# A change to a kernel

A Trainium2 kernel in Tile for eight cores. Each change is traced through the code before it is run; then its result is given, and at the end why.

## The inputs

From the reference program:

~~~python
kernel_name = 'mk_adaln_d1_jaxref_r8_b50e1b'
_drawn_inputs = setup_float32
def setup_float32(seed: int=0):
    np.random.seed(seed)
    _w = jnp.asarray
    def _L0_attn_setup():
        import jax, jax.numpy as jnp
        import numpy as np
        import math
        EPS_LN = 1e-05
        SCALE = 16.0
        def layer_norm(x, g):
            mean = jnp.mean(x, axis=-1, keepdims=True)
            var = jnp.var(x, axis=-1, keepdims=True)
            return (x - mean) * jax.lax.rsqrt(var + EPS_LN) * g
        def l2norm(t):
            n = jnp.linalg.norm(t, axis=-1, keepdims=True)
            return t / jnp.maximum(n, 1e-12)
        key = jax.random.key(0)
        ks = jax.random.split(key, 4)
        b, n, dim, h, dh = (4, 256, 128, 8, 64)
        inner = h * dh
        x = jax.random.normal(ks[0], (b, n, dim), dtype=jnp.float32)
        Wq = jax.random.normal(ks[1], (dim, inner), dtype=jnp.float32) * dim ** (-0.5)
        Wkv = jax.random.normal(ks[2], (dim, 2 * dh), dtype=jnp.float32) * dim ** (-0.5)
        Wout = jax.random.normal(ks[3], (inner, dim), dtype=jnp.float32) * inner ** (-0.5)
        norm_g = jnp.ones((dim,), dtype=jnp.float32)
        out_norm_g = jnp.ones((dim,), dtype=jnp.float32)
        return {'x': x, 'norm_g': norm_g, 'Wq': Wq, 'Wkv': Wkv, 'Wout': Wout, 'out_norm_g': out_norm_g}
    _L0_attn_in = _L0_attn_setup()
    def _L0_ffn_setup():
        import jax, jax.numpy as jnp
        import numpy as np
        B, T, D, E = (4, 128, 128, 8)
        HD = 4 * D
        key = jax.random.key(0)
        k1, k2, k3, k4 = jax.random.split(key, 4)
        std = 0.5 * D ** (-0.5)
        bound = 3.0 ** 0.5 * std
        x = jax.random.normal(k1, (B, T, D), dtype=jnp.float32)
        router_w = jax.random.normal(k2, (E, D), dtype=jnp.float32) * 0.02
        expert_fc = jax.random.uniform(k3, (E, D, HD), dtype=jnp.float32, minval=-bound, maxval=bound)
        expert_proj = jax.random.normal(k4, (E, D, HD), dtype=jnp.float32) * 0.02
        return {'x': x, 'router_w': router_w, 'expert_fc': expert_fc, 'expert_proj': expert_proj}
    _L0_ffn_in = _L0_ffn_setup()
    _L0_c = _w((lambda *s: np.random.randn(*s).astype(np.float32) * 0.05)(8, 128))
    _L0_wmod = _w((lambda *s: np.random.randn(*s).astype(np.float32) * 0.05)(128, 6 * 128) * 128 ** (-0.5))
    _d = {'L0_attn_x': _L0_attn_in['x'], 'L0_attn_norm_g': _L0_attn_in['norm_g'], 'L0_attn_Wq': _L0_attn_in['Wq'], 'L0_attn_Wkv': _L0_attn_in['Wkv'], 'L0_attn_Wout': _L0_attn_in['Wout'], 'L0_attn_out_norm_g': _L0_attn_in['out_norm_g'], 'L0_ffn_router_w': _L0_ffn_in['router_w'], 'L0_ffn_expert_fc': _L0_ffn_in['expert_fc'], 'L0_ffn_expert_proj': _L0_ffn_in['expert_proj'], 'L0_c': _L0_c, 'L0_wmod': _L0_wmod}
    _x0 = _d['L0_attn_x']
    _d['L0_attn_x'] = jax.random.normal(jax.random.fold_in(jax.random.key(0), 1), (8, 1024, 128), dtype=_x0.dtype)
    del _x0
    return _d
def setup_float32(seed=0):
    import zlib
    import numpy as np
    out = dict(_drawn_inputs(seed))
    spreads = {'L0_attn_norm_g': (1.0, 0.2), 'L0_attn_out_norm_g': (1.0, 0.2)}
    factors = {}
    for name, (base, spread) in spreads.items():
        noise = np.random.default_rng([zlib.crc32(name.encode()), seed]).standard_normal(out[name].shape)
        drawn = base * np.exp(spread * noise) if base else spread * noise
        out[name] = jnp.asarray(drawn.astype(out[name].dtype))
    for name, factor in factors.items():
        out[name] = (out[name] * factor).astype(out[name].dtype)
    return out
def setup_inputs():
    return {k: jnp.asarray(v).astype(jnp.bfloat16) for k, v in setup_float32(0).items()}
~~~

## The kernel

This version passes the check below. Parts that the changes do not touch are left out, as marked.

~~~python
import math
from collections import deque
from contextlib import ExitStack
import ml_dtypes
import numpy as np
from concourse import mybir
BF = mybir.dt.bfloat16
F32 = mybir.dt.float32
I16 = mybir.dt.int16
I32 = mybir.dt.int32
ACT = mybir.ActivationFunctionType
ALU = mybir.AluOpType
# ... lines 13 to 16 left out
NB = 4
CAP = 64
# ... lines 19 to 22 left out
def _consts():
    ident = np.eye(128, dtype=np.float32)
    upper = np.triu(np.ones((128, 128), np.float32))
    center = ident - 1.0 / 128.0
# ... lines 27 to 32 left out
    a = np.concatenate([ident, center, upper, sel, rev, part1, pad], axis=1)
    return a.astype(ml_dtypes.bfloat16)
class Handle:
    slot = None
# ... lines 37 to 51 stand in the diff
        self.ev[name] = Handle("dma", time)
    def place(self, task):
        op, prev = task[3], task[4]
        deps = ([prev] if prev is not None else []) if op.deps is None else op.deps
        deps = [self.ev.get(d) if isinstance(d, str) else d for d in deps]
        if None in deps:
            return None
        slot = 0.0
        if op.alloc:
            n, rel = self.pools[op.alloc]
            if len(rel) >= n:
                if rel[len(rel) - n] is None:
                    return None
# ... lines 65 to 70 stand in the diff
        return best
    def run(self):
        live = []
        while True:
            for task in self.tasks:
                task[3] = next(task[2], None)
                if task[3] is not None:
                    live.append(task)
            self.tasks = []
            if not live:
                return
            live.sort(key=lambda k: (k[0], k[1]))
# ... lines 83 to 96 stand in the diff
                rel.append(None)
            for f in op.free:
                p, i = (self.ev[f] if isinstance(f, str) else f).slot
                self.pools[p][1][i] = h.end
            if op.sig:
                self.ev[op.sig] = h
# ... lines 103 to 107 left out
def dv(n, ptr=0, mode=1):
    return 0.07 + n / (960.0 * mode) + 0.06 * ptr
def ac_(n, ap=0):
    return 0.07 + n / 1200.0 + 0.093 * ap
def pe(cols, mm=1, sw=0):
    return max(cols / 2000.0, 0.028 * mm) + 0.11 * sw
def po(n):
    return 0.1 + n * 0.002
def kernel(tc, ins, outs):
# ... lines 117 to 119 left out
    table = nc.inline_tensor(_consts(), name="ctab")
    itable = nc.inline_tensor(np.tile(np.arange(1, 513, dtype=np.int16), (128, 1)), name="itab")
    V, S, G, T = nc.vector, nc.scalar, nc.gpsimd, nc.tensor
# ... lines 123 to 133 stand in the diff
            return ps_m.tile(shape, dt, name="m", tag="m")
        ccol = const("ccol", [128, 1])
        nc.sync.dma_start(out=ccol[:], in_=c[:, :].rearrange("o d -> d o"))
# ... lines 137 to 141 left out
        cons = const("cons", [128, 396])
        nc.sync.dma_start(out=cons[:], in_=table[:, :])
        ident, center, upper = cons[:, 0:128], cons[:, 128:256], cons[:, 256:384]
        sel = cons[:, 384:386]
        rev = cons[:, 386:394]
        part1 = cons[:, 394:395]
        gcol = const("gcol", [128, 1])
        nc.sync.dma_start(out=gcol[:], in_=ins["L0_attn_norm_g"][:].rearrange("(d o) -> d o", o=1))
        w0 = const("w0", [128, 640])
# ... lines 151 to 158 left out
        wout = const("wout", [128, 4, 128])
# ... lines 160 to 173 left out
        es.enter_context(tc.manual_schedule(engines={ET.PE, ET.Activation, ET.DVE, ET.Pool}))
        S.preload_act_table_set("natural_log_exp_and_others")
        order.t["A"] = 1.5
# ... lines 177 to 180 left out
        ones = const("ones", [128, 128])
        G.memset(ones[:], 1.0)
        vA = const("vA", [128, 8, 65])
        G.memset(vA[:, :, 64:65], 1.0)
        def small(name, shape, dt=F32):
            return st.tile(shape, dt, name=name)
        def evac(dst, src, eng):
            if eng == "A":
# ... lines 189 to 199 stand in the diff
        dn = const("dn", [128, 8], F32)
        alph = const("alph", [128, 8], F32)
        rsall = const("rsall", [128, NB, 4, 4], F32)
        rkall = const("rkall", [128, 8])
        a2c, s2c = const("a2c", [128, 1], F32), const("s2c", [128, 1], F32)
        gag, gbf = const("gag", [128, 128]), const("gbf", [128, 128])
        woc = const("woc", [128, 4, 128])
        pjT = const("pjT", [128, 4, 8, 128])
        rT = const("rT", [128, 8])
        partf = const("partf", [128, 1], F32)
        def first_weights():
            cl = small("cl", [128, 1])
            yield Op("V", dv(1), ["ccol"])
# ... lines 213 to 215 left out
            S.activation(ce[:], cl[:], ACT.Exp, scale=-1.0)
            yield Op("V", 0.35, sig="chi")
# ... lines 218 to 220 left out
            V.tensor_tensor(chi[:], cr[:], ccol[:], ALU.mult)
            V.scalar_tensor_tensor(clo[:], cr[:], ccol[:], chi[:], ALU.mult, ALU.subtract)
            h = yield Op("P", 0.15, ["chi", "wm1"], alloc="m")
            mcol = mt([128, 2])
# ... lines 225 to 227 left out
                T.matmul(mcol[:, i : i + 1], w, clo[:], start=False, stop=True)
            yield Op("V", 0.35, [h, "cons", "wm1"], free=[h], sig="silu")
            acol = small("acol", [128, 1])
# ... lines 231 to 280 stand in the diff
            tp = mt([128, 2, 128], BF)
            for i in range(2):
                T.transpose(tp[:, i, :], z[:, i, :], ident)
            yield Op("V", dv(256), free=[h], sig=f"zT{g}")
            V.tensor_copy(zT[:, f0 : f0 + 2, :], tp[:])
        def keys(g):
# ... lines 287 to 299 stand in the diff
            yield Op("V", dv(256) + dv(128) + 2 * dv(2), sig=f"dn{g}")
            V.tensor_reduce(ss[:], sq[:, :, 0:128], AX.X, ALU.add)
            V.tensor_reduce(kn[:], sq[:, :, 128:192], AX.X, ALU.add)
# ... lines 303 to 314 stand in the diff
                kr[:].unsqueeze(2).unsqueeze(3).broadcast_to([128, 2, 2, 64]),
                ALU.mult,
            )
            h = yield Op("P", pe(256, 2), [e2], alloc="m")
            tk = mt([128, 2, 128], BF)
            for i in range(2):
                T.transpose(tk[:, i, :], kh[:, i, :, :].rearrange("p a d -> p (a d)"), ident)
            if lead:
                yield Op("A", ac_(256), [h], free=[h], sig=f"kT{g}")
            else:
                yield Op("V", dv(256), [h], free=[h], sig=f"kT{g}")
            evac(kT[:, fs, :], tk[:], "A" if lead else "V")
        def vals(g, kv, kv_h):
            fs = slice(2 * g, 2 * g + 2)
            yield Op("A", 0.2, [f"dn{g}"])
            S.activation(alph[:, fs], dn[:, fs], ACT.Ln)
            S.activation(alph[:, fs], alph[:, fs], ACT.Exp, scale=-0.5)
            yield Op("V", dv(128), free=[kv_h], sig=f"vA{g}")
            V.tensor_tensor(
                vA[:, fs, 0:64], kv[:, :, 192:256], alph[:, fs].unsqueeze(2).broadcast_to([128, 2, 64]), ALU.mult
            )
        def queries(b, pairs, lead):
            np_ = len(pairs)
            p0 = pairs[0]
# ... lines 339 to 349 stand in the diff
            sq = const(f"sq{b % 2}{p0}", [128, np_, 256])
            if lead:
# ... lines 352 to 358 stand in the diff
                e = yield Op("G", po(256 * np_), [f])
                G.tensor_tensor(sq[:], q_s[:], q_s[:], ALU.mult)
            h = yield Op("P", pe(0, 2 * np_), [e], alloc="m")
            n2 = mt([128, 2, 2 * np_])
            for i in range(np_):
                for t in range(2):
                    T.matmul(n2[:, t, 2 * i : 2 * i + 2], sq[:, i, 128 * t : 128 * t + 128], sel, start=True, stop=True)
            nq = small(f"nq{b}{p0}", [128, 2, 2 * np_])
            yield Op("V", dv(4 * np_), [h, f"dn{b}"], free=[h])
            V.scalar_tensor_tensor(
                nq[:],
                dn[:, f0 : f0 + 2].unsqueeze(2).broadcast_to([128, 2, 2 * np_]),
# ... lines 371 to 387 stand in the diff
                order.ev[f"qT{b}{p}"] = order.ev[f"qT{b}{p0}"]
            V.tensor_tensor(
# ... lines 390 to 396 stand in the diff
                T.matmul(mp[:, 128 * i : 128 * i + 128], clo[:].broadcast_to([128, 128]), wmod[:, o : o + 128], start=False, stop=True)
            for i, o in enumerate((384, 512)):
                T.matmul(mp[:, 256 + i : 257 + i], wmod[:, o : o + 128], chi[:], start=True, stop=False)
                T.matmul(mp[:, 256 + i : 257 + i], wmod[:, o : o + 128], clo[:], start=False, stop=True)
            sg = const("sg", [128, 256], F32)
            mg = const("mg", [128, 256], F32)
            yield Op("V", 0.8)
            V.tensor_scalar(a2c[:], mp[:, 257:258], 1.0, None, ALU.add)
            V.tensor_copy(s2c[:], mp[:, 256:257])
            V.tensor_scalar(sg[:], mp[:, 0:256], 0.0, 2.0, ALU.is_ge, ALU.mult)
            yield Op("V", dv(256), free=[h])
            V.scalar_tensor_tensor(mg[:], sg[:], -1.0, mp[:, 0:256], ALU.add, ALU.mult)
            yield Op("V", 2 * dv(128) + dv(256))
            V.tensor_scalar(mg[:], mg[:], 0.25, None, ALU.max)
            V.scalar_tensor_tensor(gbf[:], sg[:, 128:256], -1.0, mg[:, 128:256], ALU.add, ALU.mult)
            V.scalar_tensor_tensor(mg[:, 0:128], sg[:, 0:128], -1.0, mg[:, 0:128], ALU.add, ALU.mult)
            yield Op("V", dv(128), ["og"], sig="gates")
# ... lines 414 to 429 stand in the diff
            V.tensor_copy(rT[:], rp[:])
            for cc in range(4):
                h = yield Op("P", pe(512, 4), ["wpj"], alloc="m")
                pp = mt([128, 8, 128], BF)
                for e in range(4):
                    T.transpose(pp[:, e, :], wpj0[:, e, 128 * cc : 128 * cc + 128], ident)
                yield Op("P", pe(512, 4))
                for e in range(4, 8):
                    T.transpose(pp[:, e, :], wpj0[:, e, 128 * cc : 128 * cc + 128], ident)
                for q in range(2):
                    yield Op("V", dv(512), [h, "gates"], free=[h] if q else (), sig=f"pj{cc}")
                    V.tensor_tensor(
                        pjT[:, cc, 4 * q : 4 * q + 4, :], pp[:, 4 * q : 4 * q + 4, :],
                        gbf[:].unsqueeze(1).broadcast_to([128, 4, 128]), ALU.mult,
                    )
        units = [(b, p, j) for b in range(NB) for p in range(4) for j in range(4)]
        lead_units = [(0, p, j) for j in range(4) for p in (0, 1)]
        seq = lead_units + [u for u in units if u not in lead_units]
        s_t, pts, o_t = {}, {}, {}
        ons = [const(f"on{b}", [128, 2, 512]) for b in range(NB)]
# ... lines 450 to 456 stand in the diff
                        rows = slice(64 * a, 64 * a + 64)
                        T.matmul(
                            s[:, a, 256 * jj : 256 * jj + 256], kT[rows, 2 * j + jj, :],
                            qT[rows, p, 256 * b : 256 * b + 256], start=True, stop=True,
                        )
        def exps():
            for u in seq:
                yield Op("A", 0.91, [f"s{u}"], alloc="pt", free=[f"s{u}"], sig=f"e{u}")
                pt = pts[u] = ptp.tile([128, 2, 512], BF, name="pt")
                S.activation(pt[:], s_t.pop(u)[:], ACT.Exp, scale=16.0)
        def values():
# ... lines 468 to 474 stand in the diff
                o, pt = o_t[b, p], pts.pop(u)
                for jj in range(2):
                    for a in range(2):
                        for t in range(2):
                            k = 2 * a + t
                            i0 = 256 * jj + 128 * t
                            T.matmul(
                                o[:, k, :], pt[:, a, i0 : i0 + 128], vA[:, 2 * j + jj, :],
                                start=(j == 0 and jj == 0 and k == 0), stop=(j == 3 and jj == 1),
                                skip_group_check=True,
                            )
        def normed():
            for b in range(NB):
                for p in range(4):
                    yield Op("V", 0.5, [f"pv{(b, p, 3)}"], free=[f"pv{(b, p, 0)}"], sig=f"on{b}{p}")
# ... lines 490 to 501 left out
        def pick(tail, n, aps=0, vp=0, mode=1):
            v = ("V", dv(n, vp, mode))
            return [v, ("A", ac_(n, aps))] if tail else [v]
        def out_t(b):
            tail = b == NB - 1
            pool, key = (ps_s, "s") if tail else (ps_m, "m")
            for p in range(4):
                h = yield Op("P", pe(256, 2), [f"on{b}{p}", f"post{b - 2}"] if b > 1 else [f"on{b}{p}"], alloc="m")
                tp = mt([128, 2, 128], BF)
                for t in range(2):
                    T.transpose(tp[:, t, :], ons[b][:, t, 128 * p : 128 * p + 128], ident)
                h = yield Op(pick(tail and p == 3, 256), 0, free=[h], sig=f"oT{b}{p}")
                evac(oTs[b % 2][:, p, :, :], tp[:], h.eng)
# ... lines 515 to 543 left out
                (V if h.eng == "V" else G).tensor_tensor(dst, rl[:], rl[:], ALU.mult)
        def scatter_t(b, eb, csb, pmT):
            h = yield Op("P", pe(512, 4), [f"sl{b}"], alloc="m")
            sr = mt([128, 2, 128])
            for t in range(2):
                T.matmul(sr[:, t, :], csb[:, t : t + 1].broadcast_to([128, 128]), ident, start=True, stop=False)
                T.matmul(sr[:, t, :], eb[:, t : t + 1].broadcast_to([128, 128]), ident, start=False, stop=True)
            dr = const(f"dr{b % 2}", [128, 256], I16)
            yield Op("V", dv(256, 1), free=[h])
            V.tensor_scalar(dr[:], sr[:].rearrange("k t d -> k (t d)"), partf[:], None, ALU.subtract)
            yield Op("V", 4 * dv(256, 0, 4), sig=f"pmT{b}")
            for s in range(4):
                V.tensor_scalar(pmT[:, s, :], dr[:], 128.0 * s, None, ALU.is_equal)
        def flags():
            lim = small("lim", [128, 64])
            ok = small("ok", [128, 72], BF)
            rs = rsall[:].rearrange("k b p i -> k (b p i)")
            yield Op("V", 0.3, [f"on{NB - 1}3"])
# ... lines 562 to 568 stand in the diff
            bad = small("bad", [128, 72])
            yield Op("V", 0.3, free=[h], sig="flag")
# ... lines 571 to 574 left out
        def send(src, b):
            with tc.collective(replica_groups=[list(range(8))], shared_outs=[every[b][:]], sems=1) as cc:
                (recv,) = cc.sems
                cc.remote_dma_broadcast_einops(every[b][:], src, remote_sem=recv, repeat="R p f -> S p R f")
                cc.wait_inc(recv, 16, acquire=[every[b][:]])
            nc.sync.dma_start(
# ... lines 581 to 586 stand in the diff
            pool, key = (ps_s, "s") if tail else (ps_m, "m")
            oT = oTs[i2]
            def wt(name, shape, dt=BF):
                return const(f"{name}{i2}", shape, dt)
            def alloc(shape, dt=F32):
                return pool.tile(shape, dt, name=key, tag=key)
            deps = [f"oT{b}3", "woc"]
            if b > 1:
                deps.append(f"post{b - 2}")
            h = yield Op("P", pe(1024, 8), deps, alloc=key)
# ... lines 597 to 602 left out
            yield Op("V", 0.56)
            for t in range(2):
# ... lines 605 to 611 stand in the diff
            yield Op("V", 2 * dv(128, 1), deps=None if b else [h, "gates"], free=[h])
            for t in range(2):
                V.scalar_tensor_tensor(xg[:, t, :], op[:, t, :], r[:, t : t + 1], gag[:], ALU.mult, ALU.mult)
            yield Op("V", dv(256, 0, 2) + 0.56)
            V.tensor_tensor(x2[:], xg[:], x_sb[:, 2 * b : 2 * b + 2, :], ALU.add)
            mv2 = small(f"mv2{b}", [128, 2, 2])
            b62 = small(f"b62{b}", [128, 2, 6])
            for t in range(2):
# ... lines 620 to 626 stand in the diff
            for t in range(2):
                V.tensor_scalar(z2[:, t, :], x2[:, t, :], mv2[:, t, 0:1], r2[:, t : t + 1], ALU.subtract, ALU.mult)
            h = yield Op("P", pe(256, 2), alloc=key)
            hp = alloc([128, 2, 128], BF)
            for t in range(2):
                T.transpose(hp[:, t, :], z2[:, t, :], ident)
            h2T = wt("h2T", [128, 2, 128])
            h = yield Op(pick(tail, 256, 2, 2), 0, free=[h])
            if h.eng == "A":
                S.activation(h2T[:], hp[:], ACT.Identity, scale=a2c[:], bias=s2c[:])
            else:
                V.tensor_scalar(h2T[:], hp[:], a2c[:], s2c[:], ALU.mult, ALU.add)
            h = yield Op("P", 0.06, deps=None if b else [h, "rT"], alloc=key)
# ... lines 640 to 659 left out
            csb = rkall[:, 2 * b : 2 * b + 2]
            sl = small(f"sl{i2}", [128, 2])
            yield Op("V", 0.35, free=[h], sig=f"sl{b}")
            V.tensor_scalar(eb[:], m2[:], -float(CAP), 8.0 * CAP, ALU.mult, ALU.add)
            V.tensor_tensor(mc[:], cum[:], oh[:], ALU.mult)
# ... lines 665 to 668 left out
            order.add(prio_post + 0.5, scatter_t(b, eb, csb, pmT))
            if tail:
                order.add(prio_post + 0.6, flags())
            pm = wt("pm", [128, 2, 512])
# ... lines 673 to 714 stand in the diff
                for s in range(4):
                    T.matmul(fo[:, t, :], pmT[:, s, 128 * t : 128 * t + 128], ys[:, s, :], start=(s == 0), stop=(s == 3))
            y = ys_last if tail else wt("y", [128, 256])
            yield Op("V", dv(256), [h, "flag"] if tail else None, free=[h])
            V.tensor_tensor(
                y[:, 0:256], fo[:].rearrange("k t d -> k (t d)"), x2[:].rearrange("k t d -> k (t d)"), ALU.add
# ... lines 721 to 727 stand in the diff
        order.add(-1, queries(0, (0,), True))
        order.add(-0.5, queries(0, (1,), True))
        order.add(0, exps())
# ... lines 731 to 749 stand in the diff
        fi = const("fi", [1, 1], I32)
        V.tensor_scalar(fi[:], fl[:], 0.5, None, ALU.is_gt)
# ... lines 752 to 757 stand in the diff
                    for hd in range(8):
                        p, rows = hd // 2, slice(64 * (hd % 2), 64 * (hd % 2) + 64)
                        s = ps_s.tile([128, 2, 512], F32, name="s")
                        for i in range(2):
                            T.matmul(
                                s[:, i, :], qT[rows, p, 128 * f : 128 * f + 128],
                                kT[rows, 4 * i : 4 * i + 4, :].rearrange("d f t -> d (f t)"), start=True, stop=True,
# ... lines 765 to 767 left out
                        V.tensor_scalar(m[:], m[:], -16.0, None, ALU.mult)
                        pr = const("r_p", [128, 8, 128])
                        S.activation(
                            pr[:].rearrange("k f t -> k (f t)"), s[:].rearrange("k a t -> k (a t)"), ACT.Exp,
                            scale=16.0, bias=m[:],
# ... lines 773 to 804 left out
                    z2 = const("r_z2", [128, 128])
# ... lines 806 to 815 left out
                    V.tensor_tensor(eq[:], eq[:], rev, ALU.mult)
# ... lines 817 to 820 left out
                    for e in range(8):
                        hh = mt([128, 4, 128])
                        for cc in range(4):
                            T.matmul(hh[:, cc, :], wfc[:, e, 128 * cc : 128 * cc + 128], h2T[:], start=True, stop=True)
                        rl = const("r_rl", [128, 4, 128])
                        V.tensor_scalar(rl[:], hh[:], 0.0, None, ALU.max)
                        V.tensor_tensor(rl[:], rl[:], rl[:], ALU.mult)
                        yp = mt([128, 128])
# ... lines 829 to 835 stand in the diff
                send(y[:], b)
~~~

## The check

Each version is built for the chip and then run in the instruction-level simulator with its race detector on. The run must end, and the outputs must be finite and agree with the reference within bounds. A version can fail by a data race, a semaphore race, a deadlock, NaN or inf, wrong values, a read of memory that it has not written, or a refusal by the build. The simulator fills memory that was never written with NaN and refuses most reads of bytes that still belong to an earlier tile. Tile gives a tile its slot at its first write; tiles of one tag take their slots in the order in which the code first writes them, while other ready work may be reordered; a deadlock over slots is found when the kernel is built.

## Change 1, to the kernel above

~~~diff
--- before.py
+++ after.py
@@ -37,15 +37,22 @@
     def __init__(self, eng, end):
         self.eng, self.end = eng, end
 class Op:
-    def __init__(self, eng, dur, deps=None, alloc=None, free=(), sig=None):
+    def __init__(self, eng, dur, deps=None, alloc=None, free=(), sig=None, mode="full"):
+        self.mode = mode
         self.alts = eng if isinstance(eng, list) else [(eng, dur)]
         self.deps, self.alloc, self.free, self.sig = deps, alloc, free, sig
+def rank(q):
+    prio, op = q[1][0], q[1][3]
+    if q[2] == "A" and q[3] < 0.6:
+        return min(prio, -0.2)
+    return min(prio, 1.5) if op.free else prio
 class Order:
     def __init__(self, pools):
         self.t = {"P": 0.0, "A": 0.0, "V": 0.0, "G": 0.0}
         self.pools = {k: (n, []) for k, n in pools.items()}
         self.ev = {}
         self.tasks = []
+        self.mode = "full"
     def add(self, prio, gen):
         self.tasks.append([prio, len(self.tasks), gen, None, None])
     def at(self, name, time):
@@ -65,6 +72,8 @@
                 slot = rel[len(rel) - n] + HOP
         best = None
         for eng, dur in op.alts:
+            if eng == "P" and op.mode != self.mode:
+                dur += 0.11
             s = max([slot, self.t[eng]] + [d.end + (0.0 if d.eng in (eng, "dma") else HOP) for d in deps])
             if best is None or s + dur < best[0] + best[3]:
                 best = (s, task, eng, dur)
@@ -83,14 +92,16 @@
             cands = [q for q in map(self.place, live) if q]
             assert cands, [(k[0], k[3].alts, k[3].deps, k[3].alloc) for k in live]
             best = min(cands, key=lambda q: q[0])
-            for q in cands:
-                if q[2] == best[2] and q[1][0] < best[1][0] and q[0] < best[0] + 0.6 * best[3]:
+            for q in sorted(cands, key=rank):
+                if q[2] == best[2] and rank(q) < rank(best) and q[0] < best[0] + min(0.25, 0.6 * best[3]):
                     best = q
                     break
             start, task, eng, dur = best
             op = task[3]
             h = Handle(eng, start + dur)
             self.t[eng] = h.end
+            if eng == "P":
+                self.mode = op.mode
             if op.alloc:
                 rel = self.pools[op.alloc][1]
                 h.slot = (op.alloc, len(rel))
@@ -123,11 +134,11 @@
     with ExitStack() as es:
         cp = es.enter_context(tc.sbuf_pool(name="const", bufs=1))
         st = es.enter_context(tc.sbuf_pool(name="stat", bufs=1))
-        ptp = es.enter_context(tc.sbuf_pool(name="pt", bufs=8))
+        ptp = es.enter_context(tc.sbuf_pool(name="pt", bufs=16))
         ps_s = es.enter_context(tc.psum_pool(name="ps_s", bufs=2))
         ps_o = es.enter_context(tc.psum_pool(name="ps_o", bufs=1))
         ps_m = es.enter_context(tc.psum_pool(name="ps_m", bufs=3))
-        order = Order({"s": 2, "o": 1, "m": 3, "pt": 8})
+        order = Order({"s": 2, "o": 1, "m": 3, "pt": 16})
         def const(name, shape, dt=BF):
             return cp.tile(shape, dt, name=name)
         def mt(shape, dt=F32):
@@ -189,11 +200,10 @@
                 S.activation(dst, src, ACT.Copy)
             else:
                 V.tensor_copy(dst, src)
+        scol, ucol = const("scol", [128, 1]), const("ucol", [128, 1])
         chi, clo = const("chi", [128, 1]), const("clo", [128, 1])
         acw = const("acw", [128, 768])
         bq = const("bq", [128, 4], F32)
-        brow = const("brow", [128, 256])
-        G.memset(brow[:], 0.0)
         zT = const("zT", [128, 8, 128])
         kT = const("kT", [128, 8, 128])
         qT = const("qT", [128, 4, 1024])
@@ -231,50 +241,50 @@
             V.tensor_scalar(acol[:], mcol[:, 1:2], 1.0, None, ALU.add)
             aC = const("aC", [128, 128])
             V.tensor_scalar(aC[:], center, acol[:], None, ALU.mult)
-            scol = const("scol", [128, 1])
             V.tensor_copy(scol[:], mcol[:, 0:1])
             h = yield Op("P", 0.2, alloc="m")
             K = mt([128, 132])
             T.matmul(K[:, 0:128], center, aC[:], start=True, stop=True)
             T.matmul(K[:, 128:129], center, scol[:], start=True, stop=True)
-            yield Op("V", 0.5, [h, "gcol"])
+            yield Op("V", 0.45, [h, "gcol"])
             gK = const("gK", [128, 128])
             V.tensor_scalar(gK[:], K[:, 0:128], gcol[:], None, ALU.mult)
-            ucol = const("ucol", [128, 1])
             V.tensor_scalar(ucol[:], K[:, 128:129], gcol[:], None, ALU.mult)
             e = yield Op("A", ac_(128), [h], free=[h])
             S.activation(acw[:, 512:640], K[:, 0:128], ACT.Copy)
-            h = yield Op("P", 0.9, ["wkv", "wq", e], alloc="s")
+            h2 = yield Op("P", 0.12, ["wkv", e], alloc="m")
+            wk_ = mt([128, 132])
+            T.matmul(wk_[:, 0:128], gK[:], w0[:, 512:640], start=True, stop=True)
+            h = yield Op("P", 0.6, ["wq"], alloc="s")
             wp = ps_s.tile([128, 2, 512], F32, name="s")
-            T.matmul(wp[:, 1, 0:128], gK[:], w0[:, 512:640], start=True, stop=True)
-            T.matmul(wp[:, 1, 128:256], scol[:].broadcast_to([128, 128]), center, start=True, stop=True)
-            T.matmul(wp[:, 1, 256:384], ucol[:].broadcast_to([128, 128]), w0[:, 512:640], start=True, stop=True)
+            for p in range(4):
+                T.matmul(wk_[:, 128 + p : 129 + p], w0[:, 128 * p : 128 * p + 128], ucol[:], start=True, stop=True)
             T.matmul(wp[:, 0, :], gK[:], w0[:, 0:512], start=True, stop=True)
-            for p in range(4):
-                T.matmul(wp[:, 1, 384 + p : 385 + p], w0[:, 128 * p : 128 * p + 128], ucol[:], start=True, stop=True)
-            yield Op("A", ac_(128), [h], sig="acw_kv")
-            S.activation(acw[:, 640:768], wp[:, 1, 0:128], ACT.Copy)
-            e = yield Op("V", dv(256), [h], sig="brow")
-            V.tensor_copy(brow[0:1, :], wp[0:1, 1, 128:384])
-            yield Op("V", dv(4), [h], sig="bq")
-            V.tensor_copy(bq[:], wp[:, 1, 384:388])
-            yield Op("A", ac_(512), [h], free=[h], sig="acw_q")
-            S.activation(acw[:, 0:512], wp[:, 0, :], ACT.Copy)
+            yield Op("A", ac_(128), [h2], sig="acw_kv")
+            S.activation(acw[:, 640:768], wk_[:, 0:128], ACT.Copy)
+            yield Op("V", dv(4), [h], free=[h2], sig="bq")
+            V.tensor_copy(bq[:], wk_[:, 128:132])
+            yield Op("V", dv(256), [h], sig="acw_q0")
+            V.tensor_copy(acw[:, 0:256], wp[:, 0, 0:256])
+            order.add(2, late_weights(h, wp))
+        def late_weights(h, wp):
+            yield Op("A", ac_(256), ["hksq0"], free=[h], sig="acw_q1")
+            S.activation(acw[:, 256:512], wp[:, 0, 256:512], ACT.Copy)
         def tokens(g):
             f0 = 2 * g
             mv = small(f"mv0_{g}", [128, 2, 2])
             b6 = small(f"b60_{g}", [128, 2, 6])
-            yield Op("V", 0.56, ["x0" if g == 0 else "x1"])
+            yield Op("V", 0.66, ["x0"] if g == 0 else ["x1", f"z{g - 1}"])
             for i in range(2):
                 V.bn_stats(b6[:, i, :], x_sb[:, f0 + i, :])
             for i in range(2):
                 V.bn_aggr(mv[:, i, :], b6[:, i, :])
             r = small(f"r0_{g}", [128, 2])
-            yield Op("A", 0.3)
+            yield Op("A", 0.43)
             S.activation(r[:], mv[:, :, 1], ACT.Ln, bias=epst[:])
             S.activation(r[:], r[:], ACT.Exp, scale=-0.5)
             z = const(f"z{g}", [128, 2, 128])
-            yield Op("V", 2 * dv(128, 2, 4))
+            yield Op("V", 2 * dv(128, 2, 4), sig=f"z{g}")
             for i in range(2):
                 V.tensor_scalar(z[:, i, :], x_sb[:, f0 + i, :], mv[:, i, 0:1], r[:, i : i + 1], ALU.subtract, ALU.mult)
             h = yield Op("P", pe(256, 2), alloc="m")
@@ -287,13 +297,15 @@
             f0 = 2 * g
             fs = slice(f0, f0 + 2)
             lead = g == 0
-            kv_h = yield Op("P", pe(1024, 4), ["acw_kv", "brow", f"zT{g}"], alloc="m")
-            kv = mt([128, 2, 256])
+            kv_h = yield Op("P", pe(1024, 4), ["acw_kv", f"zT{g}"], alloc="s" if lead else "m")
+            kv = ps_s.tile([128, 2, 256], F32, name="s") if lead else mt([128, 2, 256])
             for i in range(2):
-                T.matmul(kv[:, i, :], zT[:, f0 + i, :], acw[:, 512:768], start=True, stop=False)
-                T.matmul(kv[:, i, :], ones[:], brow[:], start=False, stop=True)
+                T.matmul(kv[:, i, 0:128], zT[:, f0 + i, :], acw[:, 512:640], start=True, stop=False)
+                T.matmul(kv[:, i, 0:128], scol[:].broadcast_to([128, 128]), center, start=False, stop=True)
+                T.matmul(kv[:, i, 128:256], zT[:, f0 + i, :], acw[:, 640:768], start=True, stop=False)
+                T.matmul(kv[:, i, 128:256], ucol[:].broadcast_to([128, 128]), w0[:, 512:640], start=False, stop=True)
             sq = const(f"hksq{g}", [128, 2, 192])
-            yield Op("A", ac_(384))
+            yield Op("A", ac_(384), sig=f"hksq{g}")
             S.activation(sq[:], kv[:, :, 0:192], ACT.Square)
             ss = small(f"ss{g}", [128, 2])
             kn = small(f"kn{g}", [128, 2])
@@ -303,12 +315,12 @@
             V.tensor_scalar(dn[:, fs], ss[:], 1.0 / 128.0, EPS, ALU.mult, ALU.add)
             V.scalar_tensor_tensor(kn[:], dn[:, fs], 1e-24, kn[:], ALU.mult, ALU.max)
             kr = small(f"kr{g}", [128, 2])
-            e = yield Op("A", 0.3)
+            e = yield Op("A", 0.43)
             S.activation(kr[:], kn[:], ACT.Ln, scale=2.0**20)
             S.activation(kr[:], kr[:], ACT.Exp, scale=-0.5, bias=k10[:])
             kh = const(f"kh{g}", [128, 2, 2, 64])
             e2 = yield Op("V", dv(256), [e], sig=f"kh{g}")
-            order.add(0.5 if lead else 3, vals(g, kv, kv_h))
+            order.add(2.6, vals(g, kv, kv_h))
             V.tensor_tensor(
                 kh[:],
                 kv[:, :, 128:192].unsqueeze(2).broadcast_to([128, 2, 2, 64]),
@@ -339,11 +351,12 @@
             f0 = 2 * b
             cols = slice(256 * b, 256 * b + 256)
             zt = zT[:, f0 : f0 + 2, :].rearrange("p f t -> p (f t)")
-            deps = ["acw_q", f"zT{b}"]
+            deps = [f"acw_q{p0 // 2}", f"zT{b}"]
             if b:
                 deps.append("qT02" if b == 1 else f"qT{b - 1}{p0}")
-            h = yield Op("P", pe(256 * np_, np_), deps, alloc="m")
-            qp = mt([128, np_, 256])
+            po_ = p0 == 0 and lead
+            h = yield Op("P", pe(256 * np_, np_), deps, alloc="o" if po_ else "m")
+            qp = ps_o.tile([128, np_, 256], F32, name="o") if po_ else mt([128, np_, 256])
             for i, p in enumerate(pairs):
                 T.matmul(qp[:, i, :], acw[:, 128 * p : 128 * p + 128], zt, start=True, stop=True)
             q_s = const(f"q_s{b % 2}{p0}", [128, np_, 256])
@@ -352,7 +365,7 @@
                 e = yield Op("A", np_ * ac_(256, 1), [h, "bq"])
                 for i, p in enumerate(pairs):
                     S.activation(sq[:, i, :], qp[:, i, :], ACT.Square, bias=bq[:, p : p + 1])
-            f = yield Op("V", np_ * dv(256, 1), [h, "bq"], free=[h])
+            f = yield Op("V", np_ * dv(256, 1), [h, e, "bq"] if lead else [h, "bq"], free=[h])
             for i, p in enumerate(pairs):
                 V.tensor_scalar(q_s[:, i, :], qp[:, i, :], bq[:, p : p + 1], None, ALU.add)
             if not lead:
@@ -371,17 +384,29 @@
                 1e-24 / 256.0, n2[:], ALU.mult, ALU.max,
             )
             rq = small(f"rq{b}{p0}", [128, 2, 2 * np_], BF)
-            yield Op("A", 0.3)
+            yield Op("A", 0.43)
             S.activation(nq[:], nq[:], ACT.Ln, scale=2.0**20)
             S.activation(rq[:], nq[:], ACT.Exp, scale=-0.5, bias=k10[:])
-            h = yield Op("P", pe(256 * np_, 4 * np_, 2), alloc="m")
+            if not lead:
+                rqx = const(f"rqx{b % 2}{p0}", [128, 4 * np_, 64])
+                yield Op("G", po(128 * np_))
+                G.tensor_copy(
+                    rqx[:], rq[:].rearrange("k t a -> k (t a)").unsqueeze(2).broadcast_to([128, 4 * np_, 64])
+                )
+            h = yield Op("P", pe(256 * np_, 2 * np_), alloc="m", mode="col" if lead else "full")
             rb = mt([128, np_, 2, 128])
             for i in range(np_):
                 for t in range(2):
-                    for a in range(2):
+                    if lead:
+                        for a in range(2):
+                            T.matmul(
+                                rb[64 * a : 64 * a + 64, i, t, :],
+                                rq[:, t, 2 * i + a : 2 * i + a + 1].broadcast_to([128, 64]), ident, start=True, stop=True,
+                            )
+                    else:
+                        k = 2 * np_ * t + 2 * i
                         T.matmul(
-                            rb[64 * a : 64 * a + 64, i, t, :], rq[:, t, 2 * i + a : 2 * i + a + 1].broadcast_to([128, 64]), ident,
-                            start=True, stop=True,
+                            rb[:, i, t, :], rqx[:, k : k + 2, :].rearrange("k a d -> k (a d)"), ident, start=True, stop=True
                         )
             yield Op("V", dv(256 * np_), free=[h], sig=f"qT{b}{p0}")
             for p in pairs:
@@ -390,7 +415,7 @@
                 qT[:, p0 : p0 + np_, cols], q_s[:], rb[:].rearrange("k p t d -> k p (t d)"), ALU.mult
             )
         def mod_rows():
-            h = yield Op("P", pe(512, 8), ["silu", "wm2"], alloc="m")
+            h = yield Op("P", pe(512, 8), ["silu", "wm2", "qT01"], alloc="m")
             mp = mt([128, 260])
             for i, o in enumerate((256, 640)):
                 T.matmul(mp[:, 128 * i : 128 * i + 128], chi[:].broadcast_to([128, 128]), wmod[:, o : o + 128], start=True, stop=False)
@@ -414,16 +439,16 @@
             V.tensor_tensor(gag[:], mg[:, 0:128], og[:], ALU.mult)
         def prep_out():
             ws = small("ws", [128, 4])
-            yield Op("V", dv(512), ["wout"])
+            yield Op("V", dv(512), ["wout", "qT01"])
             V.tensor_reduce(ws[:], wout[:], AX.X, ALU.add)
             yield Op("V", dv(4))
             V.tensor_scalar(ws[:], ws[:], 1.0 / 128.0, None, ALU.mult)
             yield Op("G", po(512), sig="woc")
             G.tensor_tensor(woc[:], wout[:], ws[:].unsqueeze(2).broadcast_to([128, 4, 128]), ALU.subtract)
         def prep_experts():
-            yield Op("V", dv(1), ["cons"])
+            yield Op("V", dv(1), ["qT01"])
             V.tensor_copy(partf[:], part1)
-            h = yield Op("P", 0.05, ["rw"], alloc="m")
+            h = yield Op("P", 0.05, alloc="m")
             rp = mt([128, 8], BF)
             T.transpose(rp[:], rw0[:], ident[0:8, 0:8])
             yield Op("V", dv(8), free=[h], sig="rT")
@@ -450,7 +475,7 @@
         def scores():
             for u in seq:
                 b, p, j = u
-                yield Op("P", pe(512, 4, 1), [f"kT{j}", f"qT{b}{p}"], alloc="s", sig=f"s{u}")
+                yield Op("P", pe(512, 4), [f"kT{j}", f"qT{b}{p}"], alloc="s", sig=f"s{u}", mode="row")
                 s = s_t[u] = ps_s.tile([128, 2, 512], F32, name="s")
                 for jj in range(2):
                     for a in range(2):
@@ -468,7 +493,7 @@
             for u in units:
                 b, p, j = u
                 yield Op(
-                    "P", pe(520, 8, 1), [f"e{u}", f"vA{j}"], alloc="o" if j == 0 else None, free=[f"e{u}"], sig=f"pv{u}"
+                    "P", pe(520, 8), [f"e{u}", f"vA{j}"], alloc="o" if j == 0 else None, free=[f"e{u}"], sig=f"pv{u}"
                 )
                 if j == 0:
                     o_t[b, p] = ps_o.tile([128, 4, 65], F32, name="o")
@@ -562,7 +587,7 @@
             V.tensor_scalar(lim[:], rs, 1e-30, None, ALU.is_ge)
             V.scalar_tensor_tensor(ok[:, 0:64], rs, 1e20, lim[:], ALU.is_le, ALU.mult)
             yield Op("V", 0.1, [f"sl{NB - 1}"])
-            V.tensor_scalar(ok[:, 64:72], rkall[:], float(CAP), None, ALU.is_le)
+            V.tensor_scalar(ok[:, 64:72], rkall[:], 0.5 * float(CAP), None, ALU.is_le)
             h = yield Op("P", 0.05, alloc="m")
             cnt = mt([128, 72])
             T.matmul(cnt[:], ones[:], ok[:], start=True, stop=True)
@@ -581,6 +606,11 @@
                 out=out[:, :, :].rearrange("r (p f) d -> p r f d", f=8)[:, :, 2 * b : 2 * b + 2, :],
                 in_=every[b][:, :, 0:256].rearrange("p r (f d) -> p r f d", f=2),
             )
+        def evac_y(b, base, n, yp, ys, h, y0, tail):
+            h = yield Op(pick(tail, 128 * n), 0, [h], free=[y0], sig=f"ys{b}{base // 2}")
+            if n == 4:
+                order.ev[f"ys{b}1"] = h
+            evac(ys[:, base : base + n, :], yp[:], h.eng)
         def post(b):
             tail = b == NB - 1
             i2 = b % 2
@@ -605,7 +635,7 @@
                 V.bn_stats(b6[:, t, :], op[:, t, :])
             for t in range(2):
                 V.bn_aggr(mv[:, t, :], b6[:, t, :])
-            yield Op("A", 0.3)
+            yield Op("A", 0.43)
             r = ln_scale(mv, f"r1{b}")
             xg = wt("xg", [128, 2, 128])
             x2 = wt("x2", [128, 2, 128])
@@ -620,7 +650,7 @@
                 V.bn_stats(b62[:, t, :], x2[:, t, :])
             for t in range(2):
                 V.bn_aggr(mv2[:, t, :], b62[:, t, :])
-            yield Op("A", 0.3)
+            yield Op("A", 0.43)
             r2 = ln_scale(mv2, f"r2{b}")
             z2 = wt("z2", [128, 2, 128])
             yield Op("V", 2 * dv(128, 2, 4))
@@ -673,42 +703,45 @@
             yield Op("V", 2 * dv(512, 1, 4))
             for t in range(2):
                 V.tensor_scalar(pm[:, t, :], iota[:], sl[:, t : t + 1], None, ALU.is_equal)
-            h = yield Op("P", pe(1024, 2), alloc=key)
-            xp = alloc([128, 512])
-            for t in range(2):
-                T.matmul(xp[:], z2[:, t, :], pm[:, t, :], start=(t == 0), stop=(t == 1))
             xs = wt("xs", [128, 512])
-            g0 = h
-            for q in range(2):
-                qs = slice(256 * q, 256 * q + 256)
-                h = yield Op(pick(tail, 256, 2, 2), 0, [g0], free=[g0] if q else (), sig=f"xs{b}{q}")
+            parts = []
+            for qs in (slice(0, 256), slice(256, 512)) if tail else (slice(0, 512),):
+                h = yield Op("P", pe(2 * (qs.stop - qs.start), 2), alloc=key)
+                xp = alloc([128, qs.stop - qs.start])
+                for t in range(2):
+                    T.matmul(xp[:], z2[:, t, :], pm[:, t, qs], start=(t == 0), stop=(t == 1))
+                parts.append((qs, h, xp))
+            for q, (qs, h, xp) in enumerate(parts):
+                h = yield Op(pick(tail, qs.stop - qs.start, 2, 2), 0, [h], free=[h], sig=f"xs{b}{q}")
+                if not tail:
+                    order.ev[f"xs{b}1"] = h
                 if h.eng == "A":
-                    S.activation(xs[:, qs], xp[:, qs], ACT.Identity, scale=a2c[:], bias=s2c[:])
+                    S.activation(xs[:, qs], xp[:], ACT.Identity, scale=a2c[:], bias=s2c[:])
                 else:
-                    V.tensor_scalar(xs[:, qs], xp[:, qs], a2c[:], s2c[:], ALU.mult, ALU.add)
+                    V.tensor_scalar(xs[:, qs], xp[:], a2c[:], s2c[:], ALU.mult, ALU.add)
             r2s = wt("r2s", [128, 8, 4, CAP])
             for s in range(4):
                 order.add(prio_post + 0.1 * s, ffn(b, s, xs, r2s, pool, key, tail))
             ys = wt("ys", [128, 4, 128])
-            okey, opool = ("o", ps_o) if tail else (key, pool)
-            first = True
             for s in range(4):
                 deps = [f"sq{b}{s}", "pj3"] if tail else [f"sq{b}{k}" for k in range(4)] + ["pj3"]
-                h = yield Op("P", pe(512, 8, 1), deps, alloc=okey if first else None)
-                if first:
-                    y0 = h
-                    yp = opool.tile([128, 4, 128], F32, name=okey, tag=okey)
-                    first = False
+                if s % 2 == 0 and (tail or s == 0):
+                    okey, opool = ("o", ps_o) if tail and s else ("m", ps_m)
+                    h = y0 = yield Op("P", pe(512, 8), deps, alloc=okey, mode="col")
+                    yp = opool.tile([128, 2 if tail else 4, 128], F32, name=okey, tag=okey)
+                    base = s
+                else:
+                    h = yield Op("P", pe(512, 8), deps, mode="col")
                 for cc in range(4):
                     for i in range(2):
                         e = 2 * s + i
                         T.matmul(
-                            yp[CAP * i : CAP * i + CAP, s, :], r2s[:, e, cc, :], pjT[:, cc, e, :],
+                            yp[CAP * i : CAP * i + CAP, s - base, :], r2s[:, e, cc, :], pjT[:, cc, e, :],
                             start=(cc == 0), stop=(cc == 3),
                         )
-            for q in range(2):
-                h2 = yield Op(pick(tail, 256), 0, [h], free=[y0] if q else (), sig=f"ys{b}{q}")
-                evac(ys[:, 2 * q : 2 * q + 2, :], yp[:, 2 * q : 2 * q + 2, :], h2.eng)
+                if s == 3 or (tail and s == 1):
+                    n = s + 1 - base
+                    order.add(prio_post, evac_y(b, base, n, yp, ys, h, y0, tail))
             h = yield Op("P", pe(1024, 8), [f"ys{b}0", f"ys{b}1", f"pmT{b}"], alloc=key)
             fo = alloc([128, 2, 128])
             for t in range(2):
@@ -721,7 +754,7 @@
             )
             yield Op("G", 0.6, sig=f"post{b}")
             send(y[:], b)
-        prio_post = 6
+        prio_post = 0.5
         order.add(-2, first_weights())
         order.add(-1, tokens(0))
         order.add(-1, keys(0))
@@ -731,19 +764,19 @@
         order.add(1, scores())
         order.add(2, normed())
         for g in range(1, 4):
-            order.add(-0.4 + 0.1 * g, tokens(g))
-            order.add(-0.4 + 0.1 * g, keys(g))
+            order.add(2.1 + 0.1 * g, tokens(g))
+            order.add(2.1 + 0.1 * g, keys(g))
         order.add(3, queries(0, (2, 3), False))
-        order.add(4, values())
+        order.add(2.05, values())
         for b in range(1, NB):
-            order.add(5, queries(b, (0, 1), False))
-            order.add(5, queries(b, (2, 3), False))
+            order.add(0.8, queries(b, (0, 1), False))
+            order.add(0.8, queries(b, (2, 3), False))
         for b in range(NB):
-            order.add(prio_post - 1 + b * 0.01, out_t(b))
+            order.add(prio_post + b * 0.01, out_t(b))
             order.add(prio_post + b * 0.01, post(b))
-        order.add(8, mod_rows())
-        order.add(8, prep_out())
-        order.add(8, prep_experts())
+        order.add(3, mod_rows())
+        order.add(3.1, prep_out())
+        order.add(3.2, prep_experts())
         order.run()
         fl = const("fl", [1, 1], F32)
         V.tensor_reduce(fl[:], every[NB - 1][0:1, :, 256], AX.X, ALU.max)
@@ -752,6 +785,7 @@
         flag = nc.values_load(fi[:], min_val=0, max_val=1)
         with tc.If(flag > 0):
             for b in range(NB):
+                y = const(f"r_y{b}", [128, 258 if b == NB - 1 else 256])
                 for t in range(2):
                     f = 2 * b + t
                     on = const("r_on", [128, 512])
@@ -829,7 +863,6 @@
                         for cc in range(4):
                             T.matmul(yp[:], rl[:, cc, :], pjT[:, cc, e, :], start=(cc == 0), stop=(cc == 3))
                         V.scalar_tensor_tensor(acc[:], yp[:], oh[:, e : e + 1], acc[:], ALU.mult, ALU.add)
-                    y = const(f"r_y{b}", [128, 258 if b == NB - 1 else 256])
                     V.tensor_copy(y[:, 128 * t : 128 * t + 128], acc[:])
                 if b == NB - 1:
                     V.memset(y[:, 256:258], 0.0)
~~~

### Trace

1. The diff in order.
 - `Op.mode`, `rank`, `Order.mode`: these affect host-side ordering only.
 - `pt` goes from 8 to 16 slots.
 - `scol`, `ucol` are hoisted; `brow` is removed.
 - `first_weights`: `wk_` (tag m) and `wp` (tag s) replace one `wp`; `late_weights` is added.
 - `tokens` gains the dependency `z{g-1}`.
 - `keys`: `kv` uses tag s for g=0, and bias enters by `scol`/`ucol` matmuls.
 - `queries`: tag o for the first lead, new `rqx` on Pool.
 - Prep tasks wait for `qT01`; the dependencies "cons" and "rw" go.
 - `flags` compares with `0.5 * float(CAP)`.
 - `evac_y` is added; `xp` and `yp` are split for the tail. Priorities change.
 - `r_y{b}` moves out of the `t` loop.

2. Host ordering. `rank(q)` reads `q[1][0]` and `q[1][3]`; a candidate is `(s, task, eng, dur)`, so the fields match. Slot logic is kept: a new tile needs `rel[len(rel) - n]` set. Tile i therefore requires i−n released, and by induction every older one. Tile emission follows that order, so each `free` must sit on the last reader; the next steps test this.

3. `wk_`. Op `h2` writes `wk_[:, 0:128]`; op `h` writes columns 128..131 and `wp[:, 0, :]`. Readers: A copies `wk_[:, 0:128]`, then V copies `wk_[:, 128:132]` with `free=[h2]`. The generator emits A first, so the V copy is the last reader. Each column matmul has `start=True`, which clears bits over the bank but not data, as the Trainium skill's PSUM page states; no column is accumulated later. The tile is 132 fp32, 528 bytes, inside a bank.

4. `wp`. V copies columns 0..255, then `order.add(2, late_weights(h, wp))` runs in that same body. `late_weights` copies columns 256..511 and frees. Does its wait on `hksq0` cycle over tag s? `wp` is s tile 0, the lead `kv` is s tile 1, and there are two slots. `hksq0` needs only `kv`, so both proceed, and score tile 2 waits for `wp`. Pair 0 and 1 wait on `acw_q0` (1 // 2 = 0), columns 0..255; pairs (2,3) wait on `acw_q1`. Every read column has a writer.

5. `kv`. For i=0, columns 0..127: `start=True` with `acw`, then `scol` broadcast against `center` with `start=False`. Only after that does columns 128..255 start, clearing the bits of a finished group. For i=1 the same; 2×256 fp32 is exactly one bank. `ucol[:].broadcast_to([128, 128])` gives each row sum_k u[k]·w0[k,n], the former bias without a bf16 row. Both columns are written in `first_weights` before `acw_kv`. The readers of `kv` are Square, `kh` and last `vals`, which frees `kv_h`. `vals` waits only for `dn{g}`, so a held slot needs no further slot to be released.

6. Lead queries. `ps_o.tile(...)` [128,1,256] fp32 takes "o" with one slot. A squares `qp`, V copies it with `free=[h]`. The generator emits the A read before the V op, and the added dependency `e` sets the same order in the planner's time; Tile serializes the two on that bank, so ACT and DVE do not meet there. `values` takes "o" afterwards.

7. `rqx`. With np_=2, `rqx` is [128,8,64] bf16; Pool copies SBUF to SBUF, legal. Index k = 4t+2i selects heads 2i and 2i+1 of t; column a·64+d holds `rq[:, t, 2i+a]`. Times `ident` this fills `rb[64a+d, i, t, :]`, as the two 64-column matmuls did. For np_=2, `rb` is 512 fp32, one bank. Name reuse at b+2 follows through `qT{b-1}{p0}`.

8. Space. `pt` grows by 8×2048 = 16 KiB, `rqx` by about 4 KiB over four names. The other allocations are partly left out; the total cannot be formed.

9. `xp` and `yp`. Off the tail, one `xp` of 512 fp32 and one part; `xs{b}1` is set to the same handle. In the tail, two `xp` halves occupy two s slots, and each evacuation frees its own. `yp` off the tail is [128,4,128] on tag m, freed by `evac_y` after all four s. In the tail s=0,1 use m with `base` 0, s=2,3 use o with `base` 2; `s - base` is 0 or 1 in a two-entry tile. Signals are `ys30` and `ys31`. `evac_y` receives `h` and `y0` by value, so rebinding `y0` at s=2 does no harm. i=0 and i=1 lie in different quadrants, so their `start` flags do not clear each other.

10. Removed "cons" and "rw" in `prep_experts`. These are planner events; does an actual load wait vanish? `partf`, `cons` and `rw0` are tiles, so the DMA-to-reader wait is derived from accesses. It survives.

11. The threshold. `rkall` columns are `csb`; `scatter_t` sums `csb` and `eb` by matmul to a slot, with `eb` a multiple of 64. So `csb` is a rank in 1..64 within an expert. Each b has 256 tokens and 8 experts, mean 32. Unless every expert receives exactly 32, some rank exceeds 32. Hence `ok` is 0 for it, and the flag is raised: the branch `tc.If(flag > 0)` is expected to run. That is extra work by design, not wrong in itself, so the branch must be correct.

12. `y` in the branch. Formerly `const(f"r_y{b}")` sat in the `t` loop: with one slot, t=1 would get a new tile whose columns 0..127 were not written, and `send(y[:], b)` would read them. Now one tile covers both: t=0 writes 0..127, t=1 writes 128..255, and at b=3 the memset fills 256..257. Full coverage before `send`.

13. Do cores agree on the branch? `fl` is a max over `every[3][0:1, :, 256]`, one entry per sender, so all eight see one value. Could a fast core overwrite `every[3]` before a slow one reads `fl`? Its fourth send follows receipt of sends 0..2 from all, and those follow each peer's `fl`. For `every[0]` against a peer's earlier output DMA, `shared_outs=[every[b][:]]` declares the buffer to the collective, whose ready signals peers wait for.

14. Data for the branch: `qT`, `kT`, `wfc`, `pjT` stay complete. Score tiles put i=0 and i=1 in separate banks. `hh` and `yp` alternate over three m slots, and the `yp` chain starts at cc=0. Lines 765–767, 773–804 and 806–820 are not printed, so part of that arithmetic cannot be traced.

15. Weighing. No printed line breaks a slot, bank or accumulation rule. The riskiest new access is `send(y[:], b)` in the branch now likely taken, closed by the single `r_y{b}` allocation before the `t` loop. The remaining risk is unprinted branch arithmetic and the repeated collective. The forecast is a pass.

Verdict before the run: it passes the check (chance of passing: 70 in 100).

### Result

The version passed the check.

## Why change 1 passed

A near version read memory that it had not written, or went out of bounds:

~~~text
concourse.bass_interp.WorkerFailure: Worker process crashed during simulation: 1 (exit code 1)
Worker 1 raised RuntimeError: Attempt to read data for sbuf tensor r_y0_3345 (id: 427) accessed memory that's potentially conflicting with
- r_y0_2938 (line 143, id: 374)
~~~

From that version to this one:

~~~diff
--- before.py
+++ after.py
@@ -786,4 +786,5 @@
         with tc.If(flag > 0):
             for b in range(NB):
+                y = const(f"r_y{b}", [128, 258 if b == NB - 1 else 256])
                 for t in range(2):
                     f = 2 * b + t
@@ -863,5 +864,4 @@
                             T.matmul(yp[:], rl[:, cc, :], pjT[:, cc, e, :], start=(cc == 0), stop=(cc == 3))
                         V.scalar_tensor_tensor(acc[:], yp[:], oh[:, e : e + 1], acc[:], ALU.mult, ALU.add)
-                    y = const(f"r_y{b}", [128, 258 if b == NB - 1 else 256])
                     V.tensor_copy(y[:, 128 * t : 128 * t + 128], acc[:])
                 if b == NB - 1:
~~~

The riskiest spot is the `tc.If(flag > 0)` arm, which sends `y` a second time. The line that keeps it right is `y = const(f"r_y{b}", ...)` standing before `for t in range(2):`.

The pool behind `const` is built with `bufs=1`, and tiles of one name share its slot. With one allocation per `b`, `t = 0` writes columns 0 to 127 and `t = 1` writes 128 to 255 of the same tile. At the last `b` the memset fills 256 to 257. `send(y[:], b)` then reads only bytes that this tile wrote.

In the near version the call stood inside the `t` loop, so `t = 1` made a second tile in the same slot and wrote only its columns 128 to 255. Columns 0 to 127 still belonged to the first tile. The message names both tiles: reading `r_y0_3345` met `r_y0_2938`. The reader is likely the send for `b = 0`, since the message names no instruction. The two versions differ only in where this line stands. The deciding rule, that the simulator refuses most reads of bytes that still belong to an earlier tile, is stated by the check, and the message shows one such refusal.

The earlier passing kernel had the same call inside the loop. Likely its arm was not entered, because it tested ranks against `float(CAP)`, not half of it.

On a chip. No chip run of this version is shown, and a pass in the simulator leaves that open.

The trace in hindsight. The forecast was right. Step 12 decided it and described the near version's fault exactly.

In step 13, `cc.wait_inc` itself holds no engine; later accesses to the buffers in `acquire=` wait. The order there also rests on the ready signals tied to `shared_outs`, which that step cites for `every[0]`.

Step 11 is false in "a rank in 1..64". No printed line sets 64 as a bound; only the 256 tokens per `b` bound a count, and the old test against `CAP` existed to catch ranks above 64. Its forecast that the arm runs holds: the near version's message comes from a tile made only there.

Steps 8 and 14 left open the space total and the unprinted arm lines; the pass settles both for this run. Step 14 counts line 816 among the unprinted lines, but that line, `V.tensor_tensor(eq[:], eq[:], rev, ALU.mult)`, is printed.

To carry over. When a change makes a seldom-taken arm run, check every single-slot tile that is allocated inside a loop, filled in part on each trip, and read whole after the loop: the allocation must stand outside that loop.
